# A change to a kernel

A Trainium2 kernel in Tile. Each change is traced through the code before it is run; then its result is given, and at the end why.

## The inputs

The reference program's inputs, by name, type and shape:

~~~text
L0_attn_x: float32 [4, 1024, 256]
L0_attn_Wqkvg: float32 [1024, 256]
L0_attn_bqkvg: float32 [1024]
L0_attn_wave_frequency: float32 [16]
L0_attn_wave_damping: float32 [16]
L0_attn_wave_phase: float32 [16]
L0_attn_field_coupling: float32 [16, 16]
L0_attn_Wout: float32 [256, 256]
L0_attn_bout: float32 [256]
L0_ffn_w_gate: float32 [704, 256]
L0_ffn_w_up: float32 [704, 256]
L0_ffn_w_down: float32 [256, 704]
L1_attn_w_qkv: float32 [256, 768]
L1_attn_w_out: float32 [256, 256]
L1_attn_b_out: float32 [256]
L1_ffn_Wr: float32 [256, 8]
L1_ffn_Wg: float32 [8, 256, 512]
L1_ffn_Wu: float32 [8, 256, 512]
L1_ffn_Wd: float32 [8, 512, 256]
L1_ffn_Sg: float32 [256, 512]
L1_ffn_Su: float32 [256, 512]
L1_ffn_Sd: float32 [512, 256]
~~~

## The kernel

This version passes the check below. Parts that the changes do not touch are left out, as marked.

~~~python
from contextlib import ExitStack
import concourse.bass as bass
import concourse.tile as tile
from concourse import mybir
from concourse.masks import make_identity
F32 = mybir.dt.float32
FR = mybir.dt.float32r
BF = mybir.dt.bfloat16
I32 = mybir.dt.int32
U32 = mybir.dt.uint32
AF = mybir.ActivationFunctionType
ALU = mybir.AluOpType
# ... lines 13 to 15 left out
P = 128
# ... lines 17 to 35 left out
class Net:
    def __init__(self, tc, ctx, a, out):
        self.tc, self.nc, self.a, self.out = tc, tc.nc, a, out
        self.ctx = ctx
        self.const = ctx.enter_context(tc.tile_pool(name="const", bufs=1))
# ... lines 41 to 43 left out
    def nm(self, s):
        self.n += 1
        return f"{s}_{self.n}"
    def mm(self, dt=F32):
        return self.ps.tile([P, 512], dt, tag="mm", name=self.nm("mm"))
    def mm3(self, out, wh, wl, xh, xl, first, last):
        nc = self.nc
        nc.tensor.matmul(out, wh, xh, start=first, stop=False)
        nc.tensor.matmul(out, wl, xh, start=False, stop=False)
        nc.tensor.matmul(out, wh, xl, start=False, stop=last)
# ... lines 54 to 68 left out
    def load_split(self, pool, ap, n, name, ring):
# ... lines 70 to 72 left out
        step = min(n, 512)
        for c in range(2):
            for s in range(0, n, step):
                cs = slice(s, s + step)
                nc.gpsimd.dma_start(out=hi[:, c, cs], in_=ap[:, c, cs])
                raw = ring(step)
# ... lines 79 to 81 left out
    def layernorm(self, pool, xs, sums, n, dve=False):
        nc = self.nc
        t = lambda tag: pool.tile([P, n], F32, tag=tag, bufs=2, name=self.nm(tag))
        nm, ss, rs, nb = t("ln_nm"), t("ln_ss"), t("ln_rs"), t("ln_nb")
# ... lines 86 to 94 left out
        nc.vector.tensor_tensor(nb, nm, rs, ALU.mult)
        for j in range(n):
            nc.scalar.activation(xs[j], xs[j], AF.Identity, bias=nb[:, j : j + 1], scale=rs[:, j : j + 1])
    def rsqrt(self, t, v):
# ... lines 99 to 104 left out
        for _ in range(3):
# ... lines 106 to 111 left out
    def wave_tables(self, wp, wtp):
# ... lines 113 to 117 left out
        if True:
# ... lines 119 to 132 left out
            ph, pl, n, r, rb = t("ph"), t("pl"), t("n"), t("r"), t("rb")
            nc.vector.tensor_scalar(ph, tf, omh, None, ALU.mult)
            nc.vector.tensor_scalar(pl, tf, oml, None, ALU.mult)
# ... lines 136 to 142 left out
            rounded(n, ph)
            reduce2pi(r, ph)
            nc.vector.tensor_tensor(r, r, pl, ALU.add)
            nc.vector.tensor_scalar(rb, r, par[:, 2:3], None, ALU.add)
            outs = []
            for nm, src, shift in (("cw", r, PI / 2), ("sw", r, 0.0), ("cp", rb, PI / 2), ("sp", rb, 0.0)):
# ... lines 149 to 155 left out
                outs.append(o)
# ... lines 157 to 159 left out
            for i, nm in enumerate(("cw", "sw", "cp", "sp")):
                for cc in range(2):
                    tb = wp.tile([P, 512], F32, name=f"tab_{nm}{cc}")
                    nc.sync.dma_start(out=tb, in_=scr[i, cc * 8 : cc * 8 + 8, None, :].broadcast_to([8, 16, 512]))
                    tabs[nm, cc] = tb
# ... lines 165 to 176 left out
            nc.vector.tensor_reduce(sm, ka, AX.X, ALU.add, apply_absolute_value=True)
# ... lines 178 to 190 left out
            nc.vector.tensor_reduce(mx, fc, AX.X, ALU.max, negate=True)
# ... lines 192 to 212 left out
            for kc in range(2):
# ... lines 214 to 227 left out
                self.cmh.append(mh)
                self.cml.append(ml)
# ... lines 230 to 237 left out
    def attn0_setup(self, wp, wk):
# ... lines 239 to 250 left out
        def part(dh, dl, src):
            raw = wk.tile([P, 512], F32, tag="t", bufs=self.tb, name=self.nm("st"))
# ... lines 253 to 262 left out
    def attn0_load(self, b, blk, wk):
        nc, a = self.nc, self.a
        t0 = b * NS + blk * 512
        xh = wk.tile([P, 2, 512], FR, tag="xh", bufs=2, name=self.nm("xh"))
        xl = wk.tile([P, 2, 512], FR, tag="xl", bufs=2, name=self.nm("xl"))
        src = a["xT"][:, t0 : t0 + 512].rearrange("(c p) t -> p c t", p=P)
        for kc in range(2):
            xr = wk.tile([P, 512], F32, tag="t", bufs=self.tb, name=self.nm("xr"))
            nc.sync.dma_start(out=xr, in_=src[:, kc, :])
            self.split(xh[:, kc, :], xl[:, kc, :], xr, le="pool" if b or not blk else "dve")
        self.a0[b, blk] = (xh, xl)
    def attn0_units(self, b, wk, X):
        nc, a = self.nc, self.a
        tt = lambda n: wk.tile([P, 512], F32, tag="t", bufs=self.tb, name=self.nm(n))
# ... lines 277 to 279 left out
        def proj(m, blk):
            xh, xl = self.a0[b, blk]
            ps = self.mm()
            for kc in range(2):
                ms = slice(m * P, (m + 1) * P)
                self.mm3(ps, self.wqh[:, kc, ms], self.wql[:, kc, ms], xh[:, kc, :], xl[:, kc, :], kc == 0, kc == 1)
# ... lines 286 to 293 left out
        def kv(c, blk):
# ... lines 295 to 306 left out
            for nm, e2 in (("cw", nc.vector), ("sw", nc.gpsimd)):
# ... lines 308 to 310 left out
            for nm, om, e2 in (("cw", "cp", nc.vector), ("sw", "sp", nc.gpsimd)):
# ... lines 312 to 318 left out
            nc.vector.tensor_tensor(cv, dem["cw"], dem["sw"], ALU.add)
# ... lines 320 to 332 left out
        def couple():
            for mc in range(2):
# ... lines 335 to 343 left out
                new = lambda tag: wk.tile([P, 512], FR, tag=tag, bufs=self.ob, name=self.nm("oh"))
# ... lines 345 to 347 left out
                h1, l1 = new(f"oh{mc}"), new(f"ol{mc}")
                nc.scalar.activation(h1, qg[1, mc], AF.Identity, scale=fc)
                nc.vector.scalar_tensor_tensor(l1, qg[1, mc], fc, h1.bitcast(F32), ALU.mult, ALU.subtract)
                oh[1, mc], ol[1, mc] = h1, l1
        def load(half):
            t0 = b * NS + half * 512
            c0 = t0 // P
            ins = nc.sync.dma_start(out=X[:, c0 : c0 + 4, :], in_=a["xN"][t0 : t0 + 512, :].rearrange("(j p) d -> p j d", p=P))
            self.tc.keep_in_program_order(ins)
            x = X[:, c0 : c0 + 4, :]
            nc.gpsimd.tensor_tensor(x, x, self.bo[:, None, :].broadcast_to([P, 4, 256]), ALU.add)
        def outp(half):
# ... lines 360 to 362 left out
            for j in range(4):
                x = X[:, c0 + j, :]
# ... lines 365 to 371 left out
                res.append(x)
# ... lines 373 to 384 left out
    def quant(self, pool, src, shape, tag, bufs=2, xn_eng="dve", out_eng="dve", m_eng="act"):
# ... lines 386 to 389 left out
        nb = n // 16
        v = lambda t: t.rearrange("p (b k) -> p b k", k=16)
        bc = lambda t: t[:, :, None].broadcast_to([P, nb, 16])
        am = pool.tile([P, nb], F32, tag="am" + tag, bufs=bufs, name=self.nm("am"))
        nc.vector.tensor_reduce(am, v(src), AX.X, ALU.max, apply_absolute_value=True)
        ns = pool.tile([P, nb], F32, tag="ns" + tag, bufs=bufs, name=self.nm("ns"))
        nc.vector.tensor_scalar(ns, am, -1.0 / 6.0, -1e-12, ALU.mult, ALU.min)
        r = pool.tile([P, nb], F32, tag="rr" + tag, bufs=bufs, name=self.nm("rr"))
# ... lines 398 to 404 left out
        else:
            r2 = pool.tile([P, nb], F32, tag="r2" + tag, bufs=bufs, name=self.nm("r2"))
            nc.gpsimd.tensor_scalar(r2, r, shrink, 1.0, ALU.mult, ALU.mult)
            nc.gpsimd.tensor_tensor(v(xn), v(src), bc(r2), ALU.mult)
# ... lines 409 to 423 left out
    def ffn_setup(self, wp, st):
# ... lines 425 to 433 left out
        def up(gi, nm, part):
# ... lines 435 to 441 left out
            w = self.quant(st, wt[:, 0:512], [512], "h", xn_eng=self.sxn, out_eng=self.sout).rearrange("p (j k) -> p j k", k=256)
# ... lines 443 to 452 left out
        def down(rt):
            w = st.tile([P, 704], F32, tag="h", bufs=2, name=self.nm("wd"))
            nc.sync.dma_start(out=w, in_=a["wd"][rt * P : (rt + 1) * P, :])
            w = self.quant(st, w, [704], "h", xn_eng=self.sxn, out_eng=self.sout)
# ... lines 457 to 459 left out
                nc.tensor.transpose(pt[:, j * P : (j + 1) * P], w[:, j * P : (j + 1) * P], self.ident)
            self.split(self.wdh[:, 0:4, cs], self.wdl[:, 0:4, cs], pt.rearrange("p (j c) -> p j c", c=P))
            pt = self.mm()
            nc.tensor.transpose(pt[:, 0:P], w[:, 512:640], self.ident)
            nc.tensor.transpose(pt[:, P : 2 * P], w[:, 576:704], self.ident)
            self.split(self.wdh[:, 4, cs], self.wdl[:, 4, cs], pt[:, 0:P])
            self.split(self.wdh[64:128, 5, cs], self.wdl[64:128, 5, cs], pt[64:128, P : 2 * P])
        return [lambda gi=gi, nm=nm, part=part: up(gi, nm, part) for part in range(3) for gi, nm in enumerate(("wg", "wu"))] + [
            lambda rt=rt: down(rt) for rt in range(2)
        ]
    def ffn_units(self, blk, wk, X):
        nc = self.nc
        st = {}
        def f1(j):
            x = X[:, blk * 4 + j, :]
            xq = self.quant(wk, x, [256], "x", xn_eng="pool", out_eng="pool")
            pt = self.mm()
            for kc in range(2):
                nc.tensor.transpose(pt[:, kc * P : (kc + 1) * P], xq[:, kc * P : (kc + 1) * P], self.ident)
            xh = wk.tile([P, 256], FR, tag="fxh", name=self.nm("fxh"))
            xl = wk.tile([P, 256], FR, tag="fxl", name=self.nm("fxl"))
            self.split(xh, xl, pt[:, :256])
            st["x", j] = (xh, xl)
        def f2(j):
            xh, xl = st["x", j]
            h = wk.tile([P, 704], F32, tag="h", bufs=2, name=self.nm("h"))
            for hf in range(2):
                cs = slice(hf * 352, (hf + 1) * 352)
                gu = []
                for gi, tag in enumerate(("G", "U")):
                    pg = self.gu.tile([P, 512], F32, tag=tag, name=self.nm(tag))
                    o = pg[:, :352]
                    for kc in range(2):
                        ks = slice(kc * P, (kc + 1) * P)
                        wh, wl = self.wgh[:, kc, gi, cs], self.wgl[:, kc, gi, cs]
                        nc.tensor.matmul(o, xh[:, ks], wh, start=kc == 0, stop=False)
                        nc.tensor.matmul(o, xh[:, ks], wl, start=False, stop=False)
                        nc.tensor.matmul(o, xl[:, ks], wh, start=False, stop=kc == 1)
                    gu.append(o)
                nc.scalar.activation(h[:, cs], gu[0], AF.Silu)
                nc.vector.tensor_tensor(h[:, cs], h[:, cs], gu[1], ALU.mult)
            st["h", j] = h
        def f3(j):
            st["h", j] = self.quant(wk, st["h", j], [704], "h", xn_eng=self.hxn, m_eng=self.hm)
        def f4(j):
            h = st["h", j]
            hh = wk.tile([P, 6, P], FR, tag="hh", name=self.nm("hh"))
            hl = wk.tile([P, 6, P], FR, tag="hl", name=self.nm("hl"))
            pt = self.mm()
            for k in range(4):
                nc.tensor.transpose(pt[:, k * P : (k + 1) * P], h[:, k * P : (k + 1) * P], self.ident)
            self.split(hh[:, 0:4, :], hl[:, 0:4, :], pt.rearrange("p (j c) -> p j c", c=P))
            pt = self.mm()
# ... lines 513 to 518 stand in the diff
                nc.tensor.matmul(o, hh[:, k, :], self.wdh[:, k, :], start=k == 0, stop=False)
                nc.tensor.matmul(o, hh[:, k, :], self.wdl[:, k, :], start=False, stop=False)
                nc.tensor.matmul(o, hl[:, k, :], self.wdh[:, k, :], start=False, stop=k == 5)
            if j == 0:
                st["s"] = wk.tile([P, 4], F32, tag="sums", bufs=2, name=self.nm("sums"))
# ... lines 524 to 530 stand in the diff
        lo = wp.tile([P, 2, 256], FR, name=name + "l")
        for mc in range(2):
            ps = self.mm()
            for kc in range(2):
                nc.tensor.matmul(ps[:, :256], lT(kc, mc), r(kc), start=kc == 0, stop=kc == 1)
            self.split(hi[:, mc, :], lo[:, mc, :], ps[:, :256])
        return hi, lo
    def attn1_setup(self, wp):
        nc, a = self.nc, self.a
        with self.tc.tile_pool(name="l1st", bufs=1, side="right", reuse_waits="tile") as st:
            wq = st.tile([P, 4, 256], F32, name="l1wq")
            nc.sync.dma_start(out=wq, in_=a["wqkvT"][0:512, :].rearrange("(c p) i -> p c i", p=P))
            wo = st.tile([P, 2, 256], F32, name="l1wo")
            nc.sync.dma_start(out=wo, in_=a["wout1"].rearrange("(c p) i -> p c i", p=P))
            ms = lambda mc: slice(mc * P, (mc + 1) * P)
            self.Ah, self.Al = self.fuse(wp, st, "A", lambda kc, mc: wq[:, kc, ms(mc)], lambda kc: wq[:, 2 + kc, :], 2)
            self.Bh, self.Bl = self.fuse(wp, st, "B", lambda kc, mc: wq[:, 2 + kc, ms(mc)], lambda kc: wo[:, kc, :], 2)
            self.bo1 = wp.tile([P, 256], F32, name="bo1")
            nc.sync.dma_start(out=self.bo1, in_=a["bout1"].to_broadcast([P, 256]))
            mf = st.tile([P, 256], F32, name="maskf")
            nc.gpsimd.memset(mf, 0.0)
            nc.gpsimd.affine_select(out=mf, in_=mf, pattern=[[-1, 256]], compare_op=ALU.is_ge, fill=-3.0e38, base=128, channel_multiplier=1)
            self.mask = wp.tile([P, 256], FR, name="mask")
            nc.vector.tensor_copy(self.mask, mf)
            self.identr = wp.tile([P, P], FR, name="identr")
            nc.vector.tensor_copy(self.identr, self.ident)
    def attn1_steps(self, g0, g1, wk, X):
        nc = self.nc
        st = {}
        nb = self.ab
        def prep(g):
            c0 = g * 4
            xh = wk.tile([P, 2, 640], FR, tag="x2h", bufs=2, name=self.nm("x2h"))
            xl = wk.tile([P, 2, 640], FR, tag="x2l", bufs=2, name=self.nm("x2l"))
            if g % 2 == 0:
# ... lines 566 to 572 stand in the diff
                pt = self.mm()
# ... lines 574 to 581 stand in the diff
                py = self.mm()
                ms = slice(mc * P, (mc + 1) * P)
                for kc in range(2):
                    self.mm3(py, self.Ah[:, kc, ms], self.Al[:, kc, ms], xh[:, kc, P:640], xl[:, kc, P:640], kc == 0, kc == 1)
                self.split(yh[:, mc, :], yl[:, mc, :], py)
            st["x", g] = (xh, xl, yh, yl)
        def sim(w):
            j = w % 4
            xh, xl, yh, yl = st["x", w // 4]
            tk = slice(P + j * P, P + (j + 1) * P)
            pz = self.mm()
# ... lines 593 to 600 stand in the diff
            s = psim[:, :256]
            ks = slice(j * P, (j + 2) * P)
            js = slice(j * P, (j + 1) * P)
            nc.tensor.matmul(s, self.identr, self.mask, start=True, stop=False)
            for kc in range(2):
                self.mm3(s, yh[:, kc, js], yl[:, kc, js], xh[:, kc, ks], xl[:, kc, ks], False, kc == 1)
            mx = wk.tile([P, 1], F32, tag="mx", bufs=nb, name=self.nm("mx"))
            nc.vector.tensor_reduce(mx, s, AX.X, ALU.max)
            nm = wk.tile([P, 1], F32, tag="nmx", bufs=nb, name=self.nm("nmx"))
            nc.vector.tensor_scalar(nm, mx, -1.0 / 16.0, None, ALU.mult)
            pe = wk.tile([P, 256], F32, tag="pe", bufs=nb, name=self.nm("pe"))
            sm = wk.tile([P, 1], F32, tag="sm", bufs=nb, name=self.nm("sm"))
            nc.scalar.activation(pe, s, AF.Exp, bias=nm, scale=1.0 / 16.0, accum_out=sm)
            ri = wk.tile([P, 1], F32, tag="ri", bufs=nb, name=self.nm("ri"))
            nc.vector.reciprocal(ri, sm)
# ... lines 616 to 622 stand in the diff
                nc.tensor.transpose(ppt[:, kc * P : (kc + 1) * P], pe[:, kc * P : (kc + 1) * P], self.ident)
            k0 = kcs[0] * P
# ... lines 625 to 630 stand in the diff
                ks = slice(kc * P, (kc + 1) * P)
                z_h, z_l = st["z", w - 1 + kc]
                self.mm3(o, ph[:, ks], pl[:, ks], z_h, z_l, kc == kcs[0], kc == 1)
            x = X[:, w, :]
            if j == 0:
                st["s"] = wk.tile([P, 4], F32, tag="sums1", bufs=2, name=self.nm("sums1"))
            self.resid(x, o, st["s"], j, ri)
            if j == 3:
                c0 = g * 4
                self.layernorm(wk, [X[:, c0 + k, :] for k in range(4)], st["s"], 4, self.l1)
                nc.sync.dma_start(
                    out=self.x3d[c0 * P : (c0 + 4) * P, :].rearrange("(j p) d -> p j d", p=P), in_=X[:, c0 : c0 + 4, :]
# ... lines 643 to 661 stand in the diff
        def part(i):
            cs = slice(i * 1024, (i + 1) * 1024)
            eh = wp.tile([P, 1024], FR, tag=f"{tag}h{i}", name=self.nm("eh"))
            el = wp.tile([P, 1024], FR, tag=f"{tag}l{i}", name=self.nm("el"))
            self.split(eh, el, raw[:, cs], le=self.wle[i])
            return eh, el
        return [lambda i=i: part(i) for i in range(3)]
    def load_weights(self, raw, g, u, d):
        for i, w in enumerate((g, u, d)):
            self.nc.sync.dma_start(
                out=raw[:, i * 1024 : (i + 1) * 1024].rearrange("p (c n) -> p c n", c=2 if i < 2 else 4),
                in_=w.rearrange("(c p) n -> p c n", p=P),
            )
    def shared_weights(self, wp, st):
        raw = st.tile([P, 3072], F32, name="shraw")
        self.load_weights(raw, self.a["Sg"], self.a["Su"], self.a["Sd"])
        self.sw = [u() for u in self.split_weights(wp, raw, "sw")]
    def router_setup(self, wp, st):
        nc, a = self.nc, self.a
        wr = st.tile([P, 2, 8], F32, name="wr")
        nc.sync.dma_start(out=wr, in_=a["Wr"].rearrange("(c p) e -> p c e", p=P))
        self.wr = wp.tile([P, 2, 16], FR, name="wr16")
        self.split(self.wr[:, :, 0:8], self.wr[:, :, 8:16], wr)
        self.wsel = wp.tile([16, 8], F32, name="wsel")
        nc.vector.tensor_tensor(self.wsel, self.ident[0:16, 0:8], self.ident[0:16, 8:16], ALU.add)
    def xt(self, wk, src, tag="rx", bufs=None):
        nc = self.nc
        bufs = bufs or self.xb
        xh = wk.tile([P, 2, 256], FR, tag=tag + "h", bufs=bufs, name=self.nm("rxh"))
        xl = wk.tile([P, 2, 256], FR, tag=tag + "l", bufs=bufs, name=self.nm("rxl"))
        pt = self.mm()
        for kc in range(2):
            for s in range(2):
                o = (kc * 2 + s) * P
                nc.tensor.transpose(pt[:, o : o + P], src(s)[:, kc * P : (kc + 1) * P], self.ident)
# ... lines 697 to 710 stand in the diff
        nc.vector.tensor_copy(L[:, tile * 2 : tile * 2 + 2, :], pt[:, :16].rearrange("p (c e) -> p c e", e=8))
    def expert(self, wk, w, x, emit):
        nc = self.nc
        st = {}
        def up(mp):
            xh, xl = x()
            if mp == 0:
                st["hh"] = wk.tile([P, 4, 256], FR, tag="rhh", name=self.nm("rhh"))
                st["hl"] = wk.tile([P, 4, 256], FR, tag="rhl", name=self.nm("rhl"))
            pg, pu = self.mm(), self.mm()
            for wi, ps in enumerate((pg, pu)):
                eh, el = w()[wi]
                for i in range(2):
                    m = mp * 2 + i
                    o = ps[:, i * 256 : (i + 1) * 256]
                    for kc in range(2):
                        ws = slice(kc * 512 + m * P, kc * 512 + (m + 1) * P)
                        self.mm3(o, eh[:, ws], el[:, ws], xh[:, kc, :], xl[:, kc, :], kc == 0, kc == 1)
            sg = wk.tile([P, 512], F32, tag="rsg", name=self.nm("sg"))
            nc.scalar.activation(sg, pg, AF.Silu)
            nc.vector.tensor_tensor(sg, sg, pu, ALU.mult)
            v = sg.rearrange("p (c n) -> p c n", c=2)
            self.split(st["hh"][:, mp * 2 : mp * 2 + 2, :], st["hl"][:, mp * 2 : mp * 2 + 2, :], v)
        def down():
            eh, el = w()[2]
            hh, hl = st["hh"], st["hl"]
            po = self.mm()
            for s in range(2):
                js = slice(s * P, (s + 1) * P)
                o = po[:, s * 256 : (s + 1) * 256]
                for k in range(4):
                    ws = slice(k * 256, (k + 1) * 256)
# ... lines 743 to 761 stand in the diff
            if i < n:
                for u in seq[i][0]:
                    u()
        def prep(i):
            if i >= n:
                return []
            p = seq[i][1]
            return p() if callable(p) else p
        for i in range(ld):
            load(i)
        for u in prep(0):
            u()
        for i in range(-1, n):
            load(i + 1 + ld)
            ps = prep(i + 2)
            for u in ps[:2]:
                u()
            if i + 1 < n:
                seq[i + 1][2]()
            for u in ps[2:3]:
                u()
            if i >= 0:
                seq[i][4]()
            if i + 1 < n:
                seq[i + 1][3]()
            for u in ps[3:]:
                u()
    def routing(self, rp, L, S):
        nc, tc = self.nc, self.tc
        V = nc.vector
        ntl = (2 * T + NE * (S - 1)) // S
        sub = S // P
        nq = ntl * sub
        self.ntl, self.sub = ntl, sub
        n = [0]
        def t(shape, dt=F32):
            n[0] += 1
            return rp.tile(shape, dt, name=f"rt{n[0]}")
        b8 = lambda ap: ap[:, :, None].broadcast_to([P, 32, 8])
        w8i = t([P, 8], I32)
        nc.gpsimd.iota(w8i, pattern=[[-1, 8]], base=8, channel_multiplier=0)
        w8 = t([P, 8])
        V.tensor_copy(w8, w8i)
        w8b = w8[:, None, :].broadcast_to([P, 32, 8])
        tri = t([P, P])
        nc.gpsimd.memset(tri, 1.0)
        nc.gpsimd.affine_select(out=tri, in_=tri, pattern=[[1, P]], compare_op=ALU.is_gt, fill=0.0, base=0, channel_multiplier=-1)
        ones = t([P, P])
        nc.gpsimd.memset(ones, 1.0)
        rst = t([P, 8, 32])
        nc.gpsimd.memset(rst, 1.0)
        nc.gpsimd.memset(rst[:, :, 0:1], 0.0)
        ioi = t([P, P], I32)
# ... lines 815 to 831 left out
        V.tensor_reduce(mx, L, AX.X, ALU.max)
        V.tensor_tensor(sc, L, b8(mx), ALU.subtract)
        nc.scalar.activation(sc, sc, AF.Exp)
        sm = t([P, 32])
        V.tensor_reduce(sm, sc, AX.X, ALU.add)
# ... lines 837 to 840 left out
        for k in range(2):
            mk, ix, o = t([P, 32]), t([P, 32]), t([P, 32, 8])
            V.tensor_reduce(mk, sc, AX.X, ALU.max)
            V.tensor_tensor(tmp, sc, b8(mk), ALU.is_ge)
            V.tensor_tensor(tmp, tmp, w8b, ALU.mult)
            V.tensor_reduce(ix, tmp, AX.X, ALU.max)
# ... lines 847 to 849 left out
            m.append(mk)
            oh.append(o)
# ... lines 852 to 866 left out
        pp = self.mm()
        nc.tensor.matmul(pp[:, 0:8], tri, tp, start=True, stop=True)
# ... lines 869 to 879 left out
        V.tensor_tensor(base, base, pp[:, 0:8], ALU.add)
# ... lines 881 to 887 left out
        V.tensor_reduce(ef, te, AX.X, ALU.add)
# ... lines 889 to 894 left out
        for k in range(2):
            slot, hi_, jf = t([P, 32]), t([P, 32]), t([P, 32])
            V.tensor_tensor(tmp, oh[k], inc.rearrange("p e c -> p c e"), ALU.mult)
            V.tensor_reduce(slot, tmp, AX.X, ALU.add)
# ... lines 899 to 922 left out
        V.scalar_tensor_tensor(fa, po[:, 1, :], float(P), fa, ALU.mult, ALU.add)
        self.gix = self.const.tile([P, nq], I32, name="gix")
        V.tensor_copy(self.gix, fa)
        self.Ys = self.dram.tile([ntl * S, D], F32, name="Ys")
    def routed_units(self, wk, ew, gk, i):
        nc, a = self.nc, self.a
        st = {}
        def load():
            v = nc.sync.value_load(self.eid[0:1, i : i + 1], min_val=0, max_val=NE - 1)
            raw = ew.tile([P, 3072], F32, tag="raw", name=self.nm("raw"))
            self.load_weights(raw, *(a[n][bass.ds(v, 1)].rearrange("o k n -> (o k) n") for n in ("Wg", "Wu", "Wd")))
            st["raw"] = raw
            g = gk.tile([P, 2, 256], F32, tag="rg", bufs=3, name=self.nm("rg"))
            for s in range(2):
                q = i * 2 + s
                nc.gpsimd.indirect_dma_start(
                    out=g[:, s, :], out_offset=None, in_=self.x3d, in_offset=bass.IndirectOffsetOnAxis(ap=self.gix[:, q : q + 1], axis=0)
                )
            st["g"] = g
        def prep():
            ps = self.split_weights(ew, st["raw"], "e")
            st["w"] = []
            def x():
                st["x"] = self.xt(wk, lambda s: st["g"][:, s, :])
            return [x] + [lambda i=i: st["w"].append(ps[i]()) for i in range(3)]
        def emit(o):
            y = gk.tile([P, 2, 256], F32, tag="ry", bufs=3, name=self.nm("ry"))
            nc.scalar.activation(y, o, AF.Copy)
            nc.sync.dma_start(out=self.Ys[i * 256 : (i + 1) * 256, :].rearrange("(s p) d -> p s d", p=P), in_=y)
        return [[load], prep] + self.expert(wk, lambda: st["w"], lambda: st["x"], emit)
    def combine_units(self, gk, X, blk):
        nc = self.nc
        ys = {}
        def gather():
            for j in range(4):
                for k in range(2):
                    c = blk * 4 + j
                    y = gk.tile([P, 256], F32, tag="cy", bufs=self.cyb, name=self.nm("cy"))
                    nc.gpsimd.indirect_dma_start(
                        out=y, out_offset=None, in_=self.Ys, in_offset=bass.IndirectOffsetOnAxis(ap=self.six[:, k, c : c + 1], axis=0)
                    )
                    ys[j, k] = y
        def fin():
            res = []
            sums = gk.tile([P, 4], F32, tag="csums", bufs=2, name=self.nm("csums"))
            for j in range(4):
                c = blk * 4 + j
                x = X[:, c, :]
                nc.vector.scalar_tensor_tensor(x, ys[j, 0], self.wt[:, 0, c : c + 1], x, ALU.mult, ALU.add)
                self.resid(x, ys[j, 1], sums, j, self.wt[:, 1, c : c + 1])
                res.append(x)
            self.layernorm(gk, res, sums, 4, True)
            nc.sync.dma_start(
# ... lines 976 to 982 stand in the diff
        net.hxn, net.hm, net.sxn, net.sout, net.wle = hxn, hm, sxn, sout, wle
        net.tb, net.ob, net.cyb, net.l1, net.xb = tb, ob, cyb, l1, xb
        net.setup()
        net.moe_scratch()
        net.a1, net.a0 = {}, {}
        pool = lambda st, name, bufs=1, **k: st.enter_context(tc.tile_pool(name=name, bufs=bufs, reuse_waits="tile", **k))
        X = net.const.tile([P, 32, 256], F32, name="X")
        L = net.const.tile([P, 32, 8], F32, name="L")
        b2 = ExitStack()
        with ExitStack() as ab:
            net.ps = pool(ab, "psA", 6, space=PSUM)
            net.gu = pool(ab, "gu", 1, space=PSUM)
            ph = ExitStack()
            aw = pool(ph, "aw", 1, side="right")
            ak = pool(ph, "ak", 2, side="right")
            with ExitStack() as early:
                wt = pool(early, "wt")
                ws = net.attn0_setup(aw, ak)
                ws[0]()
                net.attn0_load(0, 1, ak)
                ws[1]()
                au = [net.attn0_units(b, ak, X) for b in range(NB)]
                for k in (0, 1):
                    for u in au[0][k]:
                        u()
                net.wave_tables(aw, wt)
            for w in ws[2:]:
                w()
            fw = pool(ab, "fw")
# ... lines 1012 to 1019 stand in the diff
            for t in range(2, 32):
                for u in au[t // 8][t % 8]:
                    u()
                ffn(t)
                if 3 <= t < 3 + len(fs):
                    fs[t - 3]()
            ph.close()
            sw = pool(ctx, "sw", 1, side="right")
            sk = pool(ctx, "sk", 2, side="right")
            bw = pool(b2, "bw", 1, side="right")
            net.attn1_setup(bw)
            with tc.tile_pool(name="shst", bufs=1, side="right", reuse_waits="tile") as shst:
                net.router_setup(bw, shst)
                net.shared_weights(sw, shst)
            net.yb, net.ab, net.vl, net.pl = b1p
# ... lines 1035 to 1069 stand in the diff
            gk = pool(ph, "gk", 2)
            with tc.tile_pool(name="rp", bufs=1, side="right", reuse_waits="tile") as rp:
                net.routing(rp, L, S)
            n = net.ntl
            sh = lambda tile: net.shared_units(sk, X, tile)
            seq = [sh(tile) for tile in range(nb1 + nb2, nb1 + nb2 + pre)]
            seq += [net.routed_units(sk, ew, gk, i) for i in range(n)]
            done = {len(seq) - 1: "gather"}
            cu = [net.combine_units(gk, X, blk) for blk in range(8)]
            for tile in range(nb1 + nb2 + pre, 16):
                seq.append(sh(tile))
            net.pipeline(seq, ldist)
            for blk in range(8):
                cu[blk][0]()
                cu[blk][1]()
_IN_ORDER = [
    "xN", "xT", "WqkvgT", "WoutT", "bq2", "wavepar", "damp2", "field_coupling", "bout", "wg", "wu", "wd",
    "wqkvT", "wout1", "bout1", "Wr", "Wg", "Wu", "Wd", "Sg", "Su", "Sd",
]
def _layouts(d):
    import numpy as np
    f = lambda n: np.ascontiguousarray(np.asarray(d[n]))
    c = np.ascontiguousarray
    x = f("L0_attn_x").reshape(T, D)
    rep = np.repeat
    wf, wdp, wph = f("L0_attn_wave_frequency"), f("L0_attn_wave_damping"), f("L0_attn_wave_phase")
    return {
        "xN": x,
        "xT": c(x.T),
        "WqkvgT": c(f("L0_attn_Wqkvg").T),
        "WoutT": c(f("L0_attn_Wout").T),
        "bq2": c(f("L0_attn_bqkvg").reshape(8, P).T),
        "wavepar": c(np.stack([rep(wf, 8), rep(wdp, 8), rep(wph, 8)], 1)),
        "damp2": c(rep(wdp, 16).reshape(2, P).T),
        "field_coupling": f("L0_attn_field_coupling"),
        "bout": f("L0_attn_bout").reshape(1, D),
        "wg": f("L0_ffn_w_gate"),
        "wu": f("L0_ffn_w_up"),
        "wd": f("L0_ffn_w_down"),
        "wqkvT": c(f("L1_attn_w_qkv").T),
        "wout1": f("L1_attn_w_out"),
        "bout1": f("L1_attn_b_out").reshape(1, D),
        "Wr": f("L1_ffn_Wr"),
        "Wg": f("L1_ffn_Wg"),
        "Wu": f("L1_ffn_Wu"),
        "Wd": f("L1_ffn_Wd"),
        "Sg": f("L1_ffn_Sg"),
        "Su": f("L1_ffn_Su"),
        "Sd": f("L1_ffn_Sd"),
    }
def kernel(**inputs):
    import concourse.bacc as _bacc
    from concourse.bass_utils import run_bass_kernel_spmd as _run
# ... lines 1123 to 1130 left out
    with tile.TileContext(nc) as tc:
        net_kernel(tc, a, out)
    r = _run(nc, [arrays], core_ids=[0])
    return r.results[0]["out_0_dram"].reshape(NB, NS, D)
~~~

## The check

Each version is built for the chip and then run in the instruction-level simulator with its race detector on. The run must end, and the outputs must be finite and agree with the reference within bounds. A version can fail by a data race, a semaphore race, a deadlock, NaN or inf, wrong values, a read of memory that it has not written, or a refusal by the build. The simulator fills memory that was never written with NaN and refuses most reads of bytes that still belong to an earlier tile. Tile gives a tile its slot at its first write; tiles of one tag take their slots in the order in which the code first writes them, while other ready work may be reordered; a deadlock over slots is found when the kernel is built.

## Change 1, to the kernel above

~~~diff
--- before.py
+++ after.py
@@ -513,6 +513,9 @@
             nc.tensor.transpose(pt[:, 0:P], h[:, 512:640], self.ident)
             nc.tensor.transpose(pt[:, P : 2 * P], h[:, 576:704], self.ident)
             self.split(hh[:, 4:6, :], hl[:, 4:6, :], pt[:, : 2 * P].rearrange("p (j c) -> p j c", c=P))
+            st["hs", j] = (hh, hl)
+        def f5(j):
+            hh, hl = st["hs", j]
             po = self.mm()
             o = po[:, :256]
             for k in range(6):
@@ -524,7 +527,7 @@
             self.resid(X[:, blk * 4 + j, :], o, st["s"], j)
             if j == 3:
                 self.layernorm(wk, [X[:, blk * 4 + k, :] for k in range(4)], st["s"], 4)
-        return [(lambda j=j: f1(j), lambda j=j: f2(j), lambda j=j: f3(j), lambda j=j: f4(j)) for j in range(4)]
+        return [(lambda j=j: f1(j), lambda j=j: f2(j), lambda j=j: f3(j), lambda j=j: f4(j), lambda j=j: f5(j)) for j in range(4)]
     def fuse(self, wp, st, name, lT, r, mcs):
         nc = self.nc
         hi = wp.tile([P, 2, 256], FR, name=name + "h")
@@ -566,7 +569,7 @@
                 nc.gpsimd.memset(xh[:, :, 0:P].bitcast(F32), 0.0)
                 nc.gpsimd.memset(xl[:, :, 0:P].bitcast(F32), 0.0)
             else:
-                ph, pl, _, _ = st["x", g - 1]
+                ph, pl = st["x", g - 1][:2]
                 nc.gpsimd.tensor_copy(xh[:, :, 0:P], ph[:, :, 512:640].bitcast(F32))
                 nc.gpsimd.tensor_copy(xl[:, :, 0:P], pl[:, :, 512:640].bitcast(F32))
             for kc in range(2):
@@ -574,8 +577,11 @@
                 for j in range(4):
                     nc.tensor.transpose(pt[:, j * P : (j + 1) * P], X[:, c0 + j, kc * P : (kc + 1) * P], self.ident)
                 self.split(xh[:, kc, P:640], xl[:, kc, P:640], pt)
+            st["x", g] = (xh, xl)
             xb = X[:, c0 : c0 + 4, :]
             nc.gpsimd.tensor_tensor(xb, xb, self.bo1[:, None, :].broadcast_to([P, 4, 256]), ALU.add)
+        def prepy(g):
+            xh, xl = st["x", g]
             yh = wk.tile([P, 2, 512], FR, tag="yh", bufs=self.yb, name=self.nm("yh"))
             yl = wk.tile([P, 2, 512], FR, tag="yl", bufs=self.yb, name=self.nm("yl"))
             for mc in range(2):
@@ -593,8 +599,8 @@
             o = pz[:, :256]
             for kc in range(2):
                 self.mm3(o, xh[:, kc, tk], xl[:, kc, tk], self.Bh[:, kc, :], self.Bl[:, kc, :], kc == 0, kc == 1)
-            zh = wk.tile([P, 256], FR, tag="zh", bufs=nb + 2, name=self.nm("zh"))
-            zl = wk.tile([P, 256], FR, tag="zl", bufs=nb + 2, name=self.nm("zl"))
+            zh = wk.tile([P, 256], FR, tag="zh", bufs=self.vl + 3, name=self.nm("zh"))
+            zl = wk.tile([P, 256], FR, tag="zl", bufs=self.vl + 3, name=self.nm("zl"))
             self.split(zh, zl, o)
             st["z", w] = (zh, zl)
             psim = self.mm()
@@ -616,7 +622,7 @@
             st["p", w] = (pe, ri)
         def pv(w):
             g, j = w // 4, w % 4
-            pe, ri = st["p", w]
+            pe = st["p", w][0]
             ppt = self.mm()
             kcs = [1] if w % 8 == 0 else [0, 1]
             for kc in kcs:
@@ -625,6 +631,12 @@
             ph = wk.tile([P, 256], FR, tag="ph", name=self.nm("ph"))
             pl = wk.tile([P, 256], FR, tag="pl", name=self.nm("pl"))
             self.split(ph[:, k0:], pl[:, k0:], ppt[:, k0:256])
+            st["pp", w] = (ph, pl)
+        def pvm(w):
+            g, j = w // 4, w % 4
+            ri = st["p", w][1]
+            ph, pl = st["pp", w]
+            kcs = [1] if w % 8 == 0 else [0, 1]
             po = self.mm()
             o = po[:, :256]
             for kc in kcs:
@@ -643,19 +655,20 @@
                 )
         def step(s):
             us = []
-            if s < 0:
-                return [lambda: prep(g0)]
-            g = g0 + (s + self.pl) // 4
-            if (s + self.pl) % 4 == 0 and g0 < g < g1:
-                us.append(lambda: prep(g))
-            w = g0 * 4 + s
-            if w < g1 * 4:
-                us.append(lambda: sim(w))
-            v = w - self.vl
-            if g0 * 4 <= v < g1 * 4:
+            v = w0 + s - self.vl
+            if w0 <= v < w1:
                 us.append(lambda: pv(v))
+            for f, lead in ((prep, self.pl + 1), (prepy, self.pl)):
+                if s + lead >= 0 and (s + lead) % 4 == 0 and g0 + (s + lead) // 4 < g1:
+                    us.append(lambda f=f, g=g0 + (s + lead) // 4: f(g))
+            if 0 <= s < w1 - w0:
+                us.append(lambda: sim(w0 + s))
+            if w0 <= v < w1:
+                us.append(lambda: pvm(v))
             return us
-        return [step(s) for s in range(-1, (g1 - g0) * 4 + self.vl)]
+        w0, w1 = g0 * 4, g1 * 4
+        self.s0 = self.pl + 1
+        return [step(s) for s in range(-self.s0, w1 - w0 + self.vl)]
     def moe_scratch(self):
         self.x3d = self.dram.tile([T, D], F32, name="x3d")
     def split_weights(self, wp, raw, tag):
@@ -697,14 +710,17 @@
         v = pt.rearrange("p (c n) -> p c n", c=2)
         self.split(xh, xl, v)
         return xh, xl
-    def router(self, wk, xh, xl, L, tile):
+    def router(self, wk, xh, xl):
         nc = self.nc
         pr = self.mm()
         for kc in range(2):
             nc.tensor.matmul(pr[:16, :256], self.wr[:, kc, :], xh[:, kc, :], start=kc == 0, stop=False)
             nc.tensor.matmul(pr[:16, :256], self.wr[:, kc, :], xl[:, kc, :], start=False, stop=kc == 1)
-        lg = wk.tile([16, 256], F32, tag="lg", bufs=1, name=self.nm("lg"))
+        lg = wk.tile([16, 256], F32, tag="lg", bufs=2, name=self.nm("lg"))
         nc.vector.tensor_copy(lg, pr[:16, :256])
+        return lg
+    def router_fin(self, lg, L, tile):
+        nc = self.nc
         pt = self.mm()
         for s in range(2):
             nc.tensor.matmul(pt[:, s * 8 : (s + 1) * 8], lg[:, s * P : (s + 1) * P], self.wsel, start=True, stop=True)
@@ -743,19 +759,24 @@
                     self.mm3(o, hh[:, k, js], hl[:, k, js], eh[:, ws], el[:, ws], k == 0, k == 3)
             emit(po.rearrange("p (s d) -> p s d", s=2))
         return [lambda: up(0), lambda: up(1), down]
-    def shared_units(self, wk, X, tile, L=None):
+    def shared_units(self, wk, X, tile, L=None, full=False):
         st = {}
         c0 = tile * 2
         def first():
             st["x"] = self.xt(wk, lambda s: X[:, c0 + s, :])
-            if L is not None:
-                self.router(wk, *st["x"], L, tile)
         def emit(o):
             x = X[:, c0 : c0 + 2, :]
             self.nc.vector.tensor_tensor(x, o, x, ALU.add)
-        return [[], [first]] + self.expert(wk, lambda: self.sw, lambda: st["x"], emit)
-    def flat(self, us, full):
-        return us[1] + (us[2:] if full else [])
+        def r1():
+            st["lg"] = self.router(wk, *st["x"])
+        def r2():
+            self.router_fin(st["lg"], L, tile)
+        ex = self.expert(wk, lambda: self.sw, lambda: st["x"], emit)
+        if L is None:
+            return [[], [first]] + ex
+        if full:
+            return [first, r1, ex[0], r2, ex[1], ex[2]]
+        return [first, r1, r2]
     def pipeline(self, seq, ld):
         n = len(seq)
         def load(i):
@@ -976,7 +997,7 @@
                 out=self.out[blk * 512 : (blk + 1) * 512, :].rearrange("(j p) d -> p j d", p=P), in_=X[:, blk * 4 : blk * 4 + 4, :]
             )
         return gather, fin
-def net_kernel(tc, a, out, nb1=2, nb2=4, pre=2, hold=0, fi=4, b1p=(1, 3, 1, 1), b2p=(2, 4, 2, 2), l1=True, lagf=10, laga=0, lags=10, xb=2, tb=9, ob=2, cyb=16, ldist=2, hxn="pool", hm="act", sxn="dve", sout="pool", wle=("dve", "dve", "dve")):
+def net_kernel(tc, a, out, nb1=2, nb2=4, pre=2, fi=2, qn=2, b1p=(1, 3, 1, 1), b2p=(2, 4, 1, 1), l1=True, lagf=10, forder=(4, 0, 1, 3, 2), laga=0, lags=6, xb=2, tb=9, ob=2, cyb=16, ldist=2, hxn="pool", hm="act", sxn="dve", sout="pool", wle=("dve", "dve", "dve")):
     S = 256
     with ExitStack() as ctx:
         net = Net(tc, ctx, a, out)
@@ -1012,8 +1033,9 @@
             fk = pool(ab, "fk", 2)
             fs = net.ffn_setup(fw, fk)
             fu = [u for blk in range(8) for u in net.ffn_units(blk, fk, X)]
+            self_order = forder
             def ffn(t):
-                for d in (3, 2, 1, 0):
+                for d in self_order:
                     i = t - lagf - d
                     if 0 <= i < 32:
                         fu[i][d]()
@@ -1035,35 +1057,42 @@
             with ExitStack() as ph:
                 bk = pool(ph, "bk1", 2, side="right")
                 n1 = net.attn1_steps(0, 4, bk, X)
-                for t in range(32, 32 + max(35 + lagf - 32, laga + len(n1), laga + lags + 16)):
+                s0 = net.s0
+                q = []
+                for t in range(32, 96):
                     ffn(t)
                     i = t - 32 - laga
                     if 0 <= i < len(n1):
                         for u in n1[i]:
                             u()
-                    i -= lags
-                    if 0 <= i and i % 2 == 0 and i // 2 < 8 - hold:
-                        for u in net.flat(net.shared_units(sk, X, i // 2, L), i // 2 < nb1):
-                            u()
+                    i -= s0 + lags
+                    if 0 <= i and i % 2 == 0 and i // 2 < 8:
+                        q += net.shared_units(sk, X, i // 2, L, i // 2 < nb1)
+                    for u in q[:qn]:
+                        u()
+                    q = q[qn:]
+                assert not q
         with b2:
             net.ps = pool(b2, "psB", 8, space=PSUM)
             net.yb, net.ab, net.vl, net.pl = b2p
             bk = pool(b2, "bk2", 2, side="right")
             n1 = net.attn1_steps(4, 8, bk, X)
-            nxt = 8 - hold
-            free = list(range(nb1, nb1 + nb2))
-            for i in range(44):
+            s0 = net.s0
+            q1, q2 = [], []
+            for tile in range(nb1, nb1 + nb2):
+                us = net.shared_units(sk, X, tile)
+                q2 += us[1] + us[2:]
+            for i in range(64):
                 if i < len(n1):
                     for u in n1[i]:
                         u()
-                if i % 2 == 0 and nxt < 16 and (nxt < 8 or i >= (nxt - 8) * 2 + lags):
-                    for u in net.flat(net.shared_units(sk, X, nxt, L), False):
-                        u()
-                    nxt += 1
-                if i % fi == fi - 1 and free and free[0] < nxt:
-                    for u in net.flat(net.shared_units(sk, X, free.pop(0)), True):
-                        u()
-            assert nxt == 16 and not free
+                k = i - s0 - lags
+                if 0 <= k and k % 2 == 0 and k // 2 < 8:
+                    q1 += net.shared_units(sk, X, 8 + k // 2, L)
+                for u in q1[:2] + q2[:fi]:
+                    u()
+                q1, q2 = q1[2:], q2[fi:]
+            assert not q1 and not q2
         with ExitStack() as ph:
             net.ps = pool(ph, "psC", 8, space=PSUM)
             ew = pool(ph, "ew", 2)
~~~

### Trace

1. Hunks in order.
- `f4` is cut after the last `self.split`. The new `f5` takes `st["hs", j]`, then `po`, the down matmuls, `sums`, resid and layernorm. The unit tuple grows to five.
- `prep` reads `st["x", g - 1][:2]`. It is cut into `prep` (x2h/x2l, transposes, bias) and `prepy` (yh/yl).
- zh/zl rings go from `nb + 2` to `self.vl + 3`.
- `pv` is cut into `pv` (transpose, ph/pl) and `pvm` (po, resid, layernorm, x3d store).
- `step` gets a new order and leads, and `self.s0` appears.
- `router` is cut into `router` and `router_fin`; lg goes from bufs 1 to 2.
- `shared_units` returns a flat list when `L` is given; `flat` disappears.
- Defaults change: `b2p=(2, 4, 1, 1)`, `lags=6`, `forder=(4, 0, 1, 3, 2)`, `fi=2`, `qn=2`; `hold` goes.
- The drivers of both attention phases change.

2. FFN ticks. `i = t - lagf - d`, with lagf 10, so f1(i) runs at t=i+10, f2 at i+11, f3 at i+12, f4 at i+13, f5 at i+14. Each stage of one i lies in a later tick than the one before, whatever the order inside a tick. First trip: t=10 f1(0), t=14 f5(0). Last: f5(31) at t=45, inside `range(32, 96)`. Every dictionary key is set before it is read.

3. FFN rings, fk with bufs 2. Tick order is f5, f1, f2, f4, f3.
- fxh: at t=20, f1(10) comes before f2(9), so tiles 9 and 10 are live in two slots. f1(11) at t=21 takes the slot of 9, whose reader f2(9) was written at t=20.
- h: at t=20, f2(9) precedes f3(8), two live. f2(10) at t=21 needs h(8), read by f3(8) at t=20.
- The quantised result: f4(7) is written before f3(8) at t=20, so one is handed over at a time. The tile inside `quant` is in left-out lines, but its consumer precedes the next producer.
- hh/hl: f5(6) leads tick 20 and f4(7) follows; two slots hold.
- sums: `j == 0` now sits in f5, and f5 runs j=0..3 in order per block.
No waiting loop appears here.

4. Could weights be late? `fs[t - 3]` has 6 + 2 units, at t=3..10. f2(0) runs at t=11 and f5(0) at t=14. All of wgh and wdh are written before.

5. Does f5, one tick later than the old f4, hand X over too late? Block g's layernorm stands at t=4g+17. `prep(g)` runs at s=4g-2, and the step list starts at s=-2 at t=32, so t=32+4g. For g=3: 29 against 44. Blocks 4 to 7 end by t=45, while the second phase comes after that loop. Tile sees the writes before the reads in program order and makes the dependency.

6. Step arithmetic, pl=1, vl=1, so s0=2. s=-2: `s + 2 == 0`, prep(0). s=-1: prepy(0). s=0: sim(0). s=1: pv(0), sim(1), pvm(0). s=2: prep(1) before sim(2). s=3: prepy(1) before sim(3). s=14: (14+2)//4=4, rejected by `< g1`. s=16: pv(15) and pvm(15) only. The length is 19. `w0, w1` are assigned before the list comprehension calls `step`; f and g are bound as defaults, v and s belong to each call. sim finds the four-element tuple that prepy stored; prepy finds the two-element tuple.

7. x2h, two slots. prep(2) at s=6 takes the slot of x(0). Its readers are prepy(0) at -1, prep(1) at 2 and sim(0..3) up to s=3, all earlier. prep(1) at s=2 reads x(0) columns 512:640, which prep(0) wrote.

8. yh with yb=1 in the first phase. prepy(1) at s=3 is written before sim(3), and sim(3) still reads yh(0). Is that a slot cycle? The split into yh(1) waits for sim(3)'s matmuls. Until then py0 and py1 hold two of six "mm" slots. sim(3) asks for pz and psim, which come after them in tag order: four in all. Earlier mm tiles (ppt of pv(2), FFN tiles) drain without needing yh(1). sim(3) needs x(0), z and yh(0), none of which depends on yh(1). Its matmuls are ready work, so they may be placed ahead of the waiting split. The cycle does not close. In the second phase yb=2 and the question is absent.

9. zh ring of 4. After sim(w), pvm(w-1) reads z(w-2) and z(w-1), three live with z(w). sim(w+1) takes the fourth slot; sim(w+2) reuses that of z(w-2), whose last reader pvm(w-1) stands two steps earlier. `kcs = [1]` at w%8==0 avoids z(-1) and, for w=16, the first phase's key. `self.vl` is 1 in both phases when sim runs.

10. pe, ri and ph. pv(w) reads pe at the next step, before sim(w+1). pvm(w) reads ri after sim(w+1); two are live of 3 or 4. ph/pl have two slots, and pvm follows pv in the same step. When w%8==0, pv writes `ph[:, k0:]` with k0=128 and pvm reads only `ks` of kc=1, so nothing unwritten is read.

11. Bias and residual. prep(g) transposes X, then adds bo1; pvm adds the attention output later. prep(1) touches chunks 4..7 while pvm(1) touches chunk 1: disjoint, and order in each chunk is as needed.

12. Shared queue, first phase. Tile k enters at t=40+2k. pvm(v) is at t=35+v, so group g's layernorm stands at 38+4g; tile 2g enters at 40+4g. X is final before xt transposes it. Total units are 2·6 + 6·3 = 30, drained two a tick; the last enter at t=54, long before 96, so `assert not q` holds. The full list runs first, r1, up0, r2, up1, down; lg and rx are written before read, one tile at a time. Only `down` alters X, after the x3d store was traced.

13. Second phase. q2 holds tiles 2..5, each `us[1] + us[2:]` = 4 units, 16 in all, two a tick: i=0..7. q1 begins at i=8. Tile 8+2g' enters at i=8+4g', the layernorm is at i=6+4g'. The last tile enters at i=22; both lists empty before 64. L gets tiles 0..7 in the first phase and 8..15 here, all sixteen before routing. Tiles 0..1, 2..5, then 6..15 in the final sequence cover every expert application once.

14. Space and legality. zh/zl are 1 KiB each per slot: 5 to 4 saves 2 KiB in the first phase, 6 to 4 saves 4 KiB in the second. lg adds 1 KiB in sk, which also lives in the last phase; that total cannot be formed from the printed lines. No new instruction kind, engine or operand appears: GpSimd still touches SBUF only, as the Trainium skill's PSUM page demands of it. po, pr and pt each get their own mm tile, so no accumulation group shares a bank with another open one.

15. Weighing. No fault followed to a failure. The riskiest accesses are the smaller zh ring, closed by `bufs=self.vl + 3` against three live tiles, and prepy(1) ahead of sim(3) with one yh slot, closed by four mm tiles out of six. What remains open is 1 KiB of lg in the last phase. The forecast is that the version passes.

Verdict before the run: it passes the check (chance of passing: 86 in 100).

### Result

The version passed the check.

## Why change 1 passed

A near version was refused by the build:

~~~text
ValueError: Not enough space for pool "bk1" with 46.875 kb per partition, max_allocated=0 in MemoryType.SB. There was 46.84375 kb per partition left
  Pool allocated at kernel.py:1009
  line 1161, in kernel: net_kernel(tc, a, out)
  line 1002, in net_kernel: with ExitStack() as ctx:
~~~

From that version to this one:

~~~diff
--- before.py
+++ after.py
@@ -600,6 +600,6 @@
             for kc in range(2):
                 self.mm3(o, xh[:, kc, tk], xl[:, kc, tk], self.Bh[:, kc, :], self.Bl[:, kc, :], kc == 0, kc == 1)
-            zh = wk.tile([P, 256], FR, tag="zh", bufs=nb + 2, name=self.nm("zh"))
-            zl = wk.tile([P, 256], FR, tag="zl", bufs=nb + 2, name=self.nm("zl"))
+            zh = wk.tile([P, 256], FR, tag="zh", bufs=self.vl + 3, name=self.nm("zh"))
+            zl = wk.tile([P, 256], FR, tag="zl", bufs=self.vl + 3, name=self.nm("zl"))
             self.split(zh, zl, o)
             st["z", w] = (zh, zl)
@@ -998,5 +998,5 @@
             )
         return gather, fin
-def net_kernel(tc, a, out, nb1=2, nb2=4, pre=2, fi=1, qn=2, b1p=(1, 3, 1, 1), b2p=(2, 4, 2, 2), l1=True, lagf=10, forder=(4, 0, 1, 3, 2), laga=0, lags=10, xb=2, tb=9, ob=2, cyb=16, ldist=2, hxn="pool", hm="act", sxn="dve", sout="pool", wle=("dve", "dve", "dve")):
+def net_kernel(tc, a, out, nb1=2, nb2=4, pre=2, fi=2, qn=2, b1p=(1, 3, 1, 1), b2p=(2, 4, 1, 1), l1=True, lagf=10, forder=(4, 0, 1, 3, 2), laga=0, lags=6, xb=2, tb=9, ob=2, cyb=16, ldist=2, hxn="pool", hm="act", sxn="dve", sout="pool", wle=("dve", "dve", "dve")):
     S = 256
     with ExitStack() as ctx:
~~~

The place most likely to break was space while `bk1` is open. The change gives `lg` two slots: `[16, 256]` F32 costs 1 KiB per partition each, and it sits in `sk`, opened before `bk1` and still live. The near version, with the old `bufs=nb + 2`, was refused: `bk1` wanted 46.875 KiB and 46.84375 KiB was left, 32 bytes short.

`bufs=self.vl + 3` keeps it right. In the first phase `b1p=(1, 3, 1, 1)` makes the rings 4 instead of 5. A `zh` or `zl` tile is 1 KiB per partition, so two tags save 2 KiB: 44.875 KiB against 46.84375. The net growth against the kernel before the change is +1 − 2 = −1 KiB there. The `b2p`, `fi` and `lags` edits do not size `bk1`, since `b1p` is the same in both versions.

The smaller ring is still enough. When `pvm(w-1)` runs after `sim(w)`, z(w-2), z(w-1) and z(w) are live; `sim(w+1)` takes the fourth slot, and `sim(w+2)` reuses the slot of z(w-2), whose last reader was written two steps earlier.

The rule that a pool must fit what is left and the two totals come from the message; the tile sizes come from the code.

On a chip. No chip run of this version is shown, and a pass in the simulator leaves that open.

The trace in hindsight. The forecast was right. Step 9 decided the ring: four slots against three live tiles, recounted and correct. Step 14 counted the 2 KiB saved in the first phase and the 1 KiB added in `sk`, but did not join them at `bk1`, the pool the near version failed on; it left the doubt at the last phase instead. The pass settles that doubt, since the build accepted every pool. Step 8 leaned on ready work being placed ahead of a waiting split; the pass shows that no deadlock was found there. Step 3 leaned on left-out lines of `quant`.

To carry over. When a change adds slots to a pool that stays open and trims rings in a later pool, add the two changes for each phase in which both live, then check that the trimmed ring still covers the live tiles.
